# A change to a kernel

A Trainium2 kernel in raw Bass. Each change is traced through the code before it is run; then its result is given, and at the end why.

## The inputs

From the reference program:

~~~python
kernel_name = 'mk_adaln_ffn_d4_seqx_r4_18e123'
~~~

The reference program's inputs, by name, type and shape:

~~~text
x: float32 [8, 512, 256]
cond_1024: float32 [8, 256]
L0_cond_Wz: float32 [512, 256]
L0_cond_bz: float32 [256]
L0_cond_Wr: float32 [512, 256]
L0_cond_br: float32 [256]
L0_cond_Wh: float32 [512, 256]
L0_cond_bh: float32 [256]
L0_cond_Wp: float32 [256, 256]
L0_cond_bp: float32 [256]
L0_ffn_gate_w: float32 [256, 8]
L0_ffn_gate_b: float32 [8]
L0_ffn_w1: float32 [8, 256, 1024]
L0_ffn_b1: float32 [8, 1024]
L0_ffn_w2: float32 [8, 1024, 256]
L0_ffn_b2: float32 [8, 256]
L1_cond_router_W: float32 [512, 8]
L1_cond_router_bias: float32 [8]
L1_cond_w1: float32 [256, 512]
L1_cond_w3: float32 [256, 512]
L1_cond_w2: float32 [512, 256]
L1_cond_W1e: float32 [8, 256, 256]
L1_cond_W2e: float32 [8, 256, 256]
L1_ffn_w1: float32 [8, 256, 128]
L1_ffn_b1: float32 [8, 128]
L1_ffn_w2: float32 [8, 128, 256]
L1_ffn_b2: float32 [8, 256]
L1_ffn_centroids: float32 [8, 256]
L1_ffn_w_route: float32 [8, 256]
L2_cond_conv_b: float32 [256]
L2_cond_Wp: float32 [256, 128]
L2_cond_bp: float32 [128]
L2_cond_Ws: float32 [256, 64]
L2_cond_bs: float32 [64]
L2_cond_A_log: float32 [64]
L2_cond_dt_log: float32 [64]
L2_cond_Wo: float32 [64, 256]
L2_cond_bo: float32 [256]
L2_ffn_wf: float32 [256, 256]
L2_ffn_uf: float32 [256, 256]
L2_ffn_bf: float32 [256]
L2_ffn_wi: float32 [256, 256]
L2_ffn_ui: float32 [256, 256]
L2_ffn_bi: float32 [256]
L2_ffn_wc: float32 [256, 256]
L2_ffn_uc: float32 [256, 256]
L2_ffn_bc: float32 [256]
L2_ffn_wo: float32 [256, 256]
L2_ffn_uo: float32 [256, 256]
L2_ffn_bo: float32 [256]
L2_ffn_in_c: float32 [256]
L3_cond_weight: float32 [256, 256]
L3_ffn_w_router: float32 [256]
L3_ffn_W1: float32 [256, 1024]
L3_ffn_b1: float32 [1024]
L3_ffn_W2: float32 [1024, 256]
L3_ffn_b2: float32 [256]
~~~

## The kernel

This version passes the check below. Parts that the changes do not touch are left out, as marked.

~~~python
from contextlib import ExitStack
import numpy as np
import concourse.bass as bass
from concourse import mybir
F32 = mybir.dt.float32
F16 = mybir.dt.float16
U32 = mybir.dt.uint32
ALU = mybir.AluOpType
ACT = mybir.ActivationFunctionType
AX_X = mybir.AxisListType.X
P = 128
B, T, D = 8, 512, 256
KD = D // P
NTOK = B * T
STEPS = 16
TURNS = T // STEPS
CHUNK = 4
HSCALE = 256.0
WSCALE = 256.0
GSCALE = HSCALE * WSCALE
E = 8
RING = 4
TILE = 512
NTILE = NTOK // TILE
NSUB = TILE // P
# ... lines 26 to 29 left out
NBLK = NTOK // P
# ... lines 31 to 33 left out
NMAX = NTOK // ET
SIDE = (NET - NET // 2, NET // 2)
MW = 16
RW = MW + D
# ... lines 38 to 40 left out
GRING = 4
TOPK3 = T // 2
NS = 64
def build_program(nc, t, out):
    ctx = ExitStack()
    with ctx:
        def sb(name, shape, dt=F32):
            return ctx.enter_context(nc.sbuf_tensor(name, shape, dt))
        def sem(name):
            return ctx.enter_context(nc.semaphore(name))
        XT = sb("XT", [P, KD, NTOK])
        HT = sb("HT", [P, KD, NTOK])
        WA = sb("WA", [P, 8192])
        WB = sb("WB", [P, 11264])
        GB = sb("GB", [P, 8192])
        ident = sb("ident", [P, P])
        ones = sb("ones", [P, P])
        RL = 17
        row_ops = sb("row_ops", [RL, 4 * D])
# ... lines 60 to 66 stand in the diff
        part_row = sb("part_row", [2, 2])
        hid = sb("hid", [P, RING, TILE])
        hidf = hid[:].rearrange("p r c -> p (r c)")
# ... lines 70 to 75 left out
        XW = 2 * ES * RW
# ... lines 77 to 82 left out
        row_out0 = GB[:, 5120:5120 + GRING * 2 * RW].rearrange("p (n c d) -> p n c d", n=GRING, c=2)
        row_out1 = GB[:, 2816:2816 + 2 * NSUB * 2 * RW].rearrange("p (n s c d) -> p n s c d", n=2, s=NSUB, c=2)
        ZW = E * 2 * RW
        zeros = WA[:, 0:ZW]
# ... lines 87 to 89 left out
        bias_unit = WA[0:2, ZW + 3072:ZW + 3072 + STEPS * B // 2].bitcast(F16)
        strict = sb("strict", [P, P])
        gk = sb("gk", [P, 2, NBLK])
        slots = sb("slots", [P, 2, NBLK], U32)
        slots1 = sb("slots1", [P, 2, NSUB, 2], U32)
        dest_turn = sb("dest_turn", [P, NBLK, 2])
# ... lines 96 to 185 left out
        srow = GB[:, 0:1024].rearrange("p (n c) -> p n c", n=2)
        smask = GB[:, 1024:1536].rearrange("p (s c) -> p s c", s=NSUB)
        beats = GB[:, 1536:2560].bitcast(F16).rearrange("p (s c) -> p s c", s=NSUB)
        ties = GB[:, 2560:2816].bitcast(F16).rearrange("p (s c) -> p s c", s=NSUB)
        first_row = GB[:, 2816:2820]
        rank = GB[:, 2820:2824]
        pick = GB[:, 2824:2828]
        xrow3 = WA[:, 0:1024].rearrange("p (n s d) -> p n s d", n=2, s=ES)
        hrow = WA[:, 5120:6144].rearrange("p (n d) -> p n d", n=GRING)
        b3_row = WA[:, 3648:3904]
        back = GB[:].rearrange("p (b d) -> p b d", d=D)
# ... lines 197 to 199 left out
        gdram = nc.dram_tensor("gates", [NTILE, E, TILE], F32, kind="Internal").ap()
        unscale = sb("unscale", [P, STEPS // 2, KD, B])
        hist = GB[:, 8192 - STEPS * 2 * KD * B:8192].rearrange("p (s j) -> p s j", s=STEPS)
# ... lines 203 to 211 left out
        gate_z = sb("gate_z", [P, KD * B])
        keep = sb("keep", [P, KD * B])
        mix_times = sb("mix_times", [P, 2 * KD * B])
# ... lines 215 to 226 stand in the diff
        rh_part, rh_full = sem("rh_part"), sem("rh_full")
        h_part, h_full = sem("h_part"), sem("h_full")
        e_part, e_full = sem("e_part"), sem("e_full")
        keep_ready, mix_ready = sem("keep_ready"), sem("mix_ready")
        hist_copied = sem("hist_copied")
        vc, ac = sem("vector_link"), sem("scalar_link")
        prefer_ready = sem("prefer_ready")
# ... lines 234 to 243 left out
        moved = [sem(f"rows_moved{i}") for i in range(GRING)]
# ... lines 245 to 284 left out
        MOVED = 32 * NBLK // GRING
        SENT = NSUB * 2 * 16
        ROWS3 = 2 * NET
        BLK3 = 2 * NBLK
        TURNED3 = NBLK + 2 * NTILE
# ... lines 290 to 292 left out
        def cols(j, n=TILE):
            return bass.ds(j * TILE, n)
        def cols_of(b):
            return bass.ds(b * P, P)
        class Link:
            def __init__(self, eng, link_sem):
                self.eng, self.sem, self.n = eng, link_sem, 0
            def __call__(self, ins):
# ... lines 301 to 326 stand in the diff
                one = bass.ds(e, 1)
                sp.dma_start(w0_up[i], t["L0_ffn_w1"].rearrange("e (k p) f -> p e k f", p=P)[:, one]).then_inc(w0_loaded[i], 16)
# ... lines 329 to 345 left out
            for i, (name, n) in enumerate((("L2_cond_A_log", NS), ("L2_cond_dt_log", NS), ("L2_cond_bp", 2 * NS), ("L2_cond_bs", NS))):
                column(small_all[0:n, i:i + 1], col(name, 0, n)).then_inc(w2s_loaded, 16)
            for g, name in enumerate(("bf", "bi", "bc", "bo")):
# ... lines 349 to 352 left out
            sp.wait_ge(prefer_ready, 2 * E + 7)
            for dst, name in ((wsh1, "w1"), (wsh3, "w3"), (wsh2, "w2")):
                sp.dma_start(dst, t["L1_cond_" + name].rearrange("(k p) f -> p k f", p=P)).then_inc(w1_loaded, 16)
            for l in range(2):
                chunks = xg[l][0:E * CAP].rearrange("(e c p n) d -> c p e (n d)", e=E, p=P, n=2)
                for c in range(NMAX):
                    sp.dma_start(chunks[c], zeros.rearrange("p (e q) -> p e q", e=E)).then_inc(xg_zeroed[l], 16)
                sp.dma_start(xg[l][E * CAP:].rearrange("(p n) d -> p (n d)", p=P), zeros[:, 0:2 * RW]).then_inc(xg_zeroed[l], 16)
            for c in range(2):
                sp.dma_start(picked_out.rearrange("(c p n) d -> c p (n d)", c=2, p=P)[c], zeros[:, 0:NTOK // 2 * D // P]).then_inc(xg_zeroed[1], 16)
            def load_rows(l, i, n):
                at = sp.value_load(etab[0:1, 1, bass.ds(n, 1)], min_val=0, max_val=E * NMAX)
                sp.dma_start(xrow[:, i], xg[l].rearrange("(n s p) d -> p n s d", p=P, s=ES)[:, bass.ds(at, 1)]).then_inc(xrow_loaded[i], 16)
# ... lines 366 to 444 left out
            def store_batch(j):
                sp.wait_ge(out_rows, j + 1)
                for k in range(KD):
                    sp.dma_start(orows[:, j, k], HT[:, k, j * TILE:(j + 1) * TILE]).then_inc(stored, 16)
            for j in range(B):
                for q in range(GRING):
# ... lines 451 to 456 left out
            for j in range(B - 4, B):
                store_batch(j)
# ... lines 459 to 466 stand in the diff
            nc.gpsimd.iota(dest_row[:], [[P, NBLK], [NTOK, 2]], base=YFIRST, channel_multiplier=1,
                           allow_small_or_imprecise_dtypes=True).then_inc(const_ready, 1)
            nc.gpsimd.iota(dest_turn[:], [[STEPS, NBLK], [NTOK, 2]], base=YFIRST, channel_multiplier=0,
                           allow_small_or_imprecise_dtypes=True).then_inc(const_ready, 1)
            nc.gpsimd.iota(dest_first[:], [[-B, 1 + STEPS]], base=B, channel_multiplier=1,
                           allow_small_or_imprecise_dtypes=True).then_inc(const_ready, 1)
            nc.gpsimd.iota(pad_row[:], [[ET, NET], [P, ES]], base=0, channel_multiplier=1,
                           allow_small_or_imprecise_dtypes=True).then_inc(const_ready, 1)
            nc.gpsimd.iota(tile_no[:], [[1, NET]], base=0, channel_multiplier=0,
# ... lines 476 to 485 stand in the diff
                nc.gpsimd.memset(region[:, e:e + 1], float(e * CAP)).then_inc(prefer_ready, 1)
            nc.gpsimd.memset(unscale[:], 1.0 / HSCALE).then_inc(prefer_ready, 1)
# ... lines 488 to 503 stand in the diff
                pool.wait_ge(row_ready, b + 1)
                for c in range(2):
                    nc.gpsimd.indirect_dma_start(xg[0], bass.IndirectOffsetOnAxis(ap=slots[:, c, b:b + 1], axis=0),
                                                 row_out0[:, q, c], None).then_inc(moved[q], 16)
            def history(it, half):
                n = STEPS // 2
                made = hist[:, half * n:(half + 1) * n].rearrange("p s (k b two) -> p s k b two", k=KD, two=2)[:, :, :, :, 1]
                if it >= 2:
                    pool.wait_ge(row_psum, it - 1)
# ... lines 513 to 520 stand in the diff
                    pool.wait_ge(xg_zeroed[0], ZEROED[0])
                    for b in range(GRING - 1):
                        scatter_block(b)
                if it > GRING:
                    scatter_block(it - 2)
                for half in range(2):
                    history(it, half)
            for b in range(TURNS - 2, NBLK):
                scatter_block(b)
            def store_tile(l, n, x):
# ... lines 531 to 534 left out
                for s in range(ES):
                    nc.gpsimd.indirect_dma_start(yg, bass.IndirectOffsetOnAxis(ap=y_dest[:, x, s:s + 1], axis=0),
# ... lines 537 to 542 left out
            for j in range(NTILE):
                pool.wait_ge(slots_ready, NBLK + j + 1)
                for s in range(NSUB):
                    pool.wait_ge(row_ready, NBLK + j * NSUB + s + 1)
                    for c in range(2):
                        nc.gpsimd.indirect_dma_start(xg[1], bass.IndirectOffsetOnAxis(ap=slots1[:, j % 2, s, c:c + 1], axis=0),
# ... lines 549 to 551 left out
            nc.gpsimd.memset(ssm_y1[NS:NS + 1], 1.0).then_inc(prefer_ready, 1)
            pool.sem_inc(o2_added, 4)
            with pool.Fori(0, NTILE // 2) as j2:
                for i in range(2):
                    for m in range(KD):
                        n = j2 * 4 + i * 2 + m
                        pool.wait_ge(o2_tanh, n + 1)
                        x_t = XT[:, m, cols(j2 * 2 + i)]
                        nc.gpsimd.tensor_tensor(x_t, x_t, y2[:, i, m], ALU.add).then_inc(o2_added, 1)
            pool.wait_ge(o2_added, 2 * B + 4)
            for b in range(NBLK):
                pool.wait_ge(ranked, b // NSUB + 1)
                pool.wait_ge(row_ready, BLK3 + b // 2 + 1)
                nc.gpsimd.indirect_dma_start(picked_rows, bass.IndirectOffsetOnAxis(ap=slots[:, 0, b:b + 1], axis=0),
                                             hrow[:, b % GRING], None).then_inc(moved[b % GRING], 16)
            picked = picked_out.rearrange("(b n s p) d -> p b n s d", b=B, s=ES, p=P)
            for j in range(B):
# ... lines 569 to 571 left out
                for b in range(j * NSUB, (j + 1) * NSUB):
                    nc.gpsimd.indirect_dma_start(back[:, b], None, picked_out,
                                                 bass.IndirectOffsetOnAxis(ap=slots[:, 0, b:b + 1], axis=0)
# ... lines 575 to 585 stand in the diff
                return x[:].rearrange("p (k b) -> p k b", k=KD)
            def both(x):
                return x.rearrange("p (a d) -> p a d", a=1).to_broadcast([P, 2, D])
            def block_rows(b, bank):
                q = b % GRING
                act.wait_ge(row_psum, b + 1)
                if b >= GRING:
                    act.wait_ge(moved[q], 32 * (b // GRING))
                nc.scalar.copy(row_out0[:, q, :, MW:], both(bank)).then_inc(row_ready, 1)
# ... lines 595 to 600 stand in the diff
                    act.wait_ge(r_psum, n)
                    nc.scalar.activation(flat(gate_r), gate_in(r_bank, s), ACT.Tanh, scale=0.5 / GSCALE).then_inc(r_ready, 1)
                    act.wait_ge(z_psum, n)
# ... lines 604 to 609 stand in the diff
                        block_gate(it - 1)
                    if (s + 1) % CHUNK == 0:
                        q = s // CHUNK
                        act.wait_ge(p_psum, it * (STEPS // CHUNK) + q + 1)
                        pin = p_bank[:, 0:KD * (STEPS // CHUNK) * B].rearrange("p (m c) -> p m c", m=KD)
                        nc.scalar.activation(flat(entry), pin[:, :, q * B:(q + 1) * B], ACT.Tanh, scale=1.0 / GSCALE).then_inc(p_ready, 1)
            for it in range(TURNS):
                gru_turn(it, *banks[it % 2 * 4:it % 2 * 4 + 4])
            block_rows(NBLK - 1, banks[1][:, 0:D])
            block_gate(NBLK - 1)
            link = Link(act, ac)
            def hidden(S, n, count, func, bias, done):
                act.wait_ge(S["up_psum"], count + 1)
                act.wait_ge(S["hid_used"], count + 1)
                nc.scalar.activation(hid[:, n], banks[n][:], func, bias=bias).then_inc(S[done], 1)
# ... lines 625 to 627 left out
            act.sem_inc(ffn[0]["hid_ready"], RING)
            S = ffn[0]
            def hidden_tile(i, n2):
                act.wait_ge(w0_loaded[i], n2 * 64 + 64)
                for f in range(F0):
# ... lines 633 to 635 left out
                    nc.scalar.activation(hid0[:, f], banks[f % RING][:, 0:ET], ACT.Gelu, bias=b0_up[:, i, f:f + 1]
# ... lines 637 to 646 left out
            def rows_out(j, s):
                act.wait_ge(row_psum, NBLK + 2 * j + s // 2 + 1)
                if j >= 2:
                    act.wait_ge(sent[j % 2], j // 2 * SENT)
                nc.scalar.copy(row_out1[:, j % 2, s, :, MW:], both(banks[6][:, s % 2 * D:(s % 2 + 1) * D])).then_inc(row_ready, 1)
            def score_tanh(j):
                act.wait_ge(score_in, NBLK + j + 1)
# ... lines 654 to 671 left out
            def copy_up(i, expert):
                nc.scalar.copy(w1_up[i], w1e[:, expert]).then_inc(up_copied, 1)
            def copy_down(i, expert):
                nc.scalar.copy(w1_down[i], w2e[:, expert]).then_inc(down_copied, 1)
# ... lines 676 to 699 left out
            def square(j):
                act.wait_ge(x_added, NTILE + j + 1)
                if j:
                    act.wait_ge(logit_psum, NBLK + NTILE + j)
# ... lines 704 to 706 left out
            def logits_copy(j):
                act.wait_ge(logit_psum, NBLK + NTILE + j + 1)
                if j:
                    act.wait_ge(logit_turned, j)
                nc.scalar.copy(gate_logitT, banks[7][0:RL]).then_inc(logitT_ready, 1)
# ... lines 712 to 717 left out
            def gates_copy(j):
# ... lines 719 to 721 left out
                nc.scalar.copy(gT[:, j % 2], banks[6][0:NSUB * E, 0:P]).then_inc(gT_ready, 1)
# ... lines 723 to 752 left out
            nc.scalar.activation(small2[:, 5:7], small2[:, 5:7], ACT.Ln, bias=1.0).then_inc(softplus_log, 1)
            for g in range(4):
                act.wait_ge(wz_psum, g + 1)
                nc.scalar.copy(wz[:, g], banks[g][0:NS + 1, 0:D]).then_inc(wz_ready, 1)
            for h in range(2):
                for j in range(h * HB, (h + 1) * HB):
                    c = slice(j * TILE, (j + 1) * TILE)
                    bank = banks[j % 4 * 2]
                    act.wait_ge(p2_psum, j * 2 + 1)
                    nc.scalar.activation(ssm_b[:, c], bank[0:NS], ACT.Identity, bias=small_all[0:NS, 2:3]).then_inc(ssm_taken[0], 1)
                    nc.scalar.activation(ssm_c[:, c], bank[NS:2 * NS], ACT.Tanh, bias=small_all[NS:2 * NS, 2:3]).then_inc(ssm_taken[0], 1)
# ... lines 764 to 767 left out
                nc.scalar.activation(ssm[:, c], ssm[:, c], ACT.Ln, bias=1.0).then_inc(softplus_log, 1)
            act.wait_ge(cell_ready, 2)
            act.sem_inc(gate2_ready, 6)
# ... lines 771 to 778 left out
            for m in range(KD):
                act.wait_ge(cpart_psum, m + 1)
                nc.scalar.activation(cpart[:, m], banks[6 + m][:], ACT.Identity, bias=gb2[:, 3, m:m + 1]).then_inc(cpart_ready, 1)
# ... lines 782 to 789 left out
            act.sem_inc(c3_ready, 2)
            with act.Fori(0, B // 4) as j4:
                for j, m in ((j4 * 4 + x, m) for x in range(4) for m in range(KD)):
                    act.wait_ge(c3_psum, j * 2 + m + 1 + 4)
                    nc.scalar.activation(HT[:, m, cols(j)], banks[m][:], ACT.Identity, scale=d3[:, m, bass.ds(j, 1)]).then_inc(c3_ready, 1)
            def take_scores(j):
# ... lines 796 to 798 left out
                nc.scalar.copy(srow[:, j % 2], banks[6][:]).then_inc(s3_row, 1)
            take_scores(0)
            for j in range(B):
# ... lines 802 to 807 left out
                for h in range(2):
# ... lines 809 to 812 left out
                    nc.scalar.copy(hrow[:, 2 * h:2 * h + 2].rearrange("p n d -> p (n d)"), banks[h][:]).then_inc(row_ready, 1)
                for k in range(KD):
                    act.wait_ge(base_psum, 2 * j + k + 1)
                    nc.scalar.copy(HT[:, k, j * TILE:(j + 1) * TILE], banks[4 + k][:]).then_inc(base_ready, 1)
            S = ffn[3]
            act.sem_inc(S["hid_ready"], RING)
            with act.Fori(0, B // 4) as j4:
                for j, f in ((j4 * 4 + x, f) for x in range(4) for f in range(F3)):
                    act.wait_ge(S["up_psum"], j * F3 + f + 1)
                    act.wait_ge(S["hid_used"], j * F3 + f + 1)
                    nc.scalar.activation(hid0[:, f], banks[f % RING][:, 0:ET], ACT.Gelu_apprx_tanh, bias=b3_up[:, f:f + 1]
                                         ).then_inc(S["hid_ready"], 1)
# ... lines 825 to 844 stand in the diff
                nc.vector.scalar_tensor_tensor(wpart[:, g, 1], wraw[:, g], wscale(g), wpart[:, g, 0], ALU.mult, ALU.subtract
                                               ).then_inc(wsplit, 1)
# ... lines 847 to 862 left out
            def route_block(b, logit_bank, rank_bank, total_bank):
                q = b % GRING
# ... lines 865 to 894 left out
                if b >= GRING:
                    dve.wait_ge(moved[q], 32 * (b // GRING))
# ... lines 897 to 908 left out
                for c, mask in enumerate((r_mask1, r_mask2)):
# ... lines 910 to 923 left out
            def route_turn(it):
                bank = banks[it % 2 * 4 + 3]
                return route_block(it - 1, bank[:, 64:64 + E], bank[:, 72:72 + E], bank[:, 80:80 + E])
            ROUTE_AT = {4: 3, 5: 3, 6: 3, 7: 3, 8: 1, 12: 1, 14: 3, 15: 3}
            NP = STEPS // CHUNK
# ... lines 929 to 935 stand in the diff
            link(V.tensor_scalar(dest_first[:, 0:1], dest_first[:, 0:1], float(-B), float(T), ALU.add, ALU.mult))
            link(V.scalar_tensor_tensor(dest_first[:, 0:1], dest_first[:, 1:2], 1.0 - B * T, dest_first[:, 0:1], ALU.mult, ALU.add))
# ... lines 938 to 940 left out
            for it in range(TURNS):
                if it:
                    routes.append(route_turn(it))
                for s in range(STEPS):
                    n = it * STEPS + s
# ... lines 946 to 954 left out
                    dve.wait_ge(keep_ready, n + 1)
                    nc.vector.tensor_tensor(odd(mix_plus[:]), keep[:], h, ALU.mult).then_inc(mix_ready, 1)
# ... lines 957 to 963 stand in the diff
                    nc.vector.tensor_tensor(h_low[:], odd(hist[:, s]), odd(h_high[:]), ALU.subtract).then_inc(h_part, 1)
                    if (s + 1) % CHUNK == 0:
# ... lines 966 to 969 left out
                    if it:
                        for _ in range(ROUTE_AT.get(s, 0)):
# ... lines 972 to 974 left out
            for _ in route_block(NBLK - 1, banks[0][:, 0:E], banks[2][:, 0:E], banks[3][:, 0:E]):
# ... lines 976 to 1004 left out
            dve.wait_ge(ranks_taken, NBLK)
# ... lines 1006 to 1026 left out
            dve.sem_inc(S["out_free"], 1)
# ... lines 1028 to 1053 left out
            def expert_tiles(l):
                take_rows(l, 0, 0)
                first = 4 if l == 0 else 0
# ... lines 1057 to 1079 left out
            dve.sem_inc(S["out_free"], 1)
            dve.sem_inc(S["hid_ready"], RING)
# ... lines 1082 to 1089 left out
            def shared_out(j):
# ... lines 1091 to 1095 left out
                dve.sem_inc(ffn[1]["out_done"], 1)
            wide = lambda x: x.to_broadcast([P, NSUB, E])
            def choose(j):
                dve.wait_ge(logit_psum, NBLK + j + 1)
# ... lines 1100 to 1102 left out
                dve.wait_ge(score_th, NBLK + j + 1)
# ... lines 1104 to 1107 left out
                dve.wait_ge(masks_ready, NBLK + j + 1)
# ... lines 1109 to 1126 left out
            def place(j):
                dve.wait_ge(prefix_psum, NBLK + j + 1)
                V.tensor_tensor(q_pos, banks[7][:, 64:64 + NSUB * E].rearrange("p (s e) -> p s e", e=E),
                                region[:].rearrange("p (a e) -> p a e", a=1).to_broadcast([P, NSUB, E]), ALU.add).then_inc(ranks_taken, 1)
                dve.wait_ge(ranks_taken, NBLK + j + 1)
# ... lines 1132 to 1143 left out
            for j in range(NTILE):
# ... lines 1145 to 1151 left out
                else:
                    dve.wait_ge(prefix_psum, NBLK + NTILE + 1)
# ... lines 1154 to 1175 left out
            def gates(j):
# ... lines 1177 to 1182 left out
            dve.sem_inc(S["out_free"], 1)
            dve.sem_inc(S["hid_ready"], RING)
# ... lines 1185 to 1209 left out
            def mixture_tile(j):
# ... lines 1211 to 1233 left out
                dve.sem_inc(S["out_done"], 1)
# ... lines 1235 to 1288 left out
            dve.sem_inc(o2_sum, 4)
# ... lines 1290 to 1306 left out
            with dve.Fori(0, B // 2) as j2:
                for i in range(2):
                    j = j2 * 2 + i
                    dve.wait_ge(c3_psum, j * 2 + 2)
                    for k in range(KD):
                        V.tensor_scalar(hid[:, 2 * i + k], XT[:, k, cols(j)], ys3[:, k, bass.ds(j, 1)], None, ALU.mult).then_inc(xs3_ready, 1)
            link(V.memset(first_row, -float(TILE)))
            def compare(j):
                row = srow[:, j % 2]
                dve.wait_ge(s3_row, j + 1)
                for s in range(NSUB):
                    V.tensor_tensor(smask[:, s], row[:, s * P:(s + 1) * P], ident[:], ALU.mult).then_inc(own, 1)
# ... lines 1319 to 1323 left out
                V.tensor_tensor(x_t, x_t, HT[:, :, j * TILE:(j + 1) * TILE], ALU.add).then_inc(xh_sum, 1)
# ... lines 1325 to 1347 left out
            dve.sem_inc(S["out_free"], 1)
            dve.wait_ge(xgT_psum, ROWS3 + 1)
            V.tensor_copy(flat(xgT[:, 0]), banks[6][:]).then_inc(xgT_ready, 1)
            def finish_batch(j):
                for q in range(NSUB):
                    dve.wait_ge(moved[q], MOVED3 + 16 * B + 16 * (j + 1))
                    at = HT[:, q // 2, j * TILE + q % 2 * D:j * TILE + (q % 2 + 1) * D]
                    b = j * NSUB + q
                    ins = V.scalar_tensor_tensor(at, back[:, b], gk[:, 0, b:b + 1], at, ALU.mult, ALU.add)
# ... lines 1357 to 1368 left out
                if j:
                    finish_batch(j - 1)
# ... lines 1371 to 1391 stand in the diff
            def projections(it, r_bank, z_bank, c_bank, p_bank):
                gate_banks = (r_bank, z_bank, c_bank, p_bank)
                def bias(g, m):
                    w = W if g < 3 else NP * B
                    nc.tensor.matmul(gate_banks[g][:, m * w:(m + 1) * w], gbias_part[:, g, m * P:(m + 1) * P], bias_unit[:, 0:w],
                                     start=m == 0, stop=False, skip_group_check=True)
                def inputs(g, m, k):
                    nc.tensor.matmul(gate_banks[g][:, m * W:(m + 1) * W], wx[:, g, k, m * P:(m + 1) * P],
                                     xview[:, k, bass.ds(it * STEPS, STEPS)], start=False, stop=False, skip_group_check=True)
                return bias, inputs
            def recur(bank, g, width, s, part, wait):
                for a in range(2):
                    if wait:
                        wait(a)
                    for m in range(KD):
                        for k in range(KD):
                            for w in range(2 - a):
                                last = nc.tensor.matmul(bank[:, m * width + s * B:m * width + (s + 1) * B],
                                                        wpart[:, g, w, k, m * P:(m + 1) * P],
                                                        part[a][:, k * B:(k + 1) * B],
                                                        start=False, stop=True, skip_group_check=True)
# ... lines 1413 to 1419 stand in the diff
                if k == KD - 1:
                    i.then_inc(logit_psum, 1)
            def block_turn(b, o, k, first):
                if k == 0 and not first:
                    pe.wait_ge(logits_taken, b + 1)
                i = nc.tensor.matmul(o[:, k * P:(k + 1) * P], hturn[:, b % 2, k], ident[:],
                                     start=first and k == 0, stop=k == KD - 1, is_transpose=True, skip_group_check=True)
                if k == KD - 1:
                    i.then_inc(row_psum, 1)
            def block_ranks(b, o, w, first):
                if w is strict:
                    pe.wait_ge(masks_ready, b + 1)
                    if not first:
                        pe.wait_ge(row_ready, b + 1)
# ... lines 1434 to 1442 stand in the diff
                        inputs(g, m, k)
                if it:
                    b = it - 1
                    if s in (2, 3):
                        block_logits(b, p_bank[:, 64:64 + E], s - 2, False)
                    if s in (6, 7):
                        block_turn(b, p_bank[:, 128:128 + D], s - 6, False)
                    if s == 12:
# ... lines 1451 to 1462 stand in the diff
                        wait = lambda a: pe.wait_ge(e_part, (it * NP + s // CHUNK) * 2 + a + 1)
                    else:
                        wait = lambda a: pe.wait_ge(h_part, (n - 1) * 2 + a + 1)
# ... lines 1466 to 1472 stand in the diff
                        if it and s == 11:
                            pe.wait_ge(row_ready, it)
                        recur(gates[3], 3, NP * B, s // CHUNK, h_parts,
# ... lines 1476 to 1487 stand in the diff
            pe.wait_ge(p_ready, TURNS * NP + 1)
            b = NBLK - 1
# ... lines 1490 to 1498 left out
            for k in range(KD):
                nc.tensor.transpose(banks[7][:, k * 2 * E:k * 2 * E + E], cent[:, half_of(k)], ident[0:E, 0:E])
                last = nc.tensor.transpose(banks[7][:, k * 2 * E + E:(k + 1) * 2 * E], route[:, half_of(k)], ident[0:E, 0:E])
# ... lines 1502 to 1508 left out
            pe.sem_inc(S["hid_used"], F0)
            def turn_tile(l, i, n2):
                pe.wait_ge(xrow_loaded[i], (l * SIDE[i] + n2) * 16 + 16)
                for k in range(KD):
                    for s in range(ES):
                        last = nc.tensor.transpose(banks[6][:, k * ET + s * P:k * ET + (s + 1) * P], xrow[:, i, s, MW + k * P:MW + (k + 1) * P], ident[:])
# ... lines 1515 to 1542 left out
            def turn_pair(l, j):
                pe.wait_ge(pair_summed, l * NTILE + j + 1)
                if l == 0 and j:
                    pe.wait_ge(row_ready, NBLK + j * NSUB)
                    pe.wait_ge(ranks_taken, NBLK + j)
# ... lines 1548 to 1554 left out
            def turn_rows(j, h):
                if h == 0:
                    pe.wait_ge(x_added, j + 1)
                else:
                    pe.wait_ge(row_ready, NBLK + j * NSUB + 2)
# ... lines 1560 to 1570 left out
            def ranks(j):
                pe.wait_ge(masks_ready, NBLK + j + 1)
# ... lines 1573 to 1579 left out
                nc.tensor.matmul(o, ones[:], q_total.rearrange("p (a e) -> p a e", a=1).to_broadcast([P, NSUB, E]),
                                 start=False, stop=True, skip_group_check=True).then_inc(prefix_psum, 1)
# ... lines 1582 to 1587 left out
            pe.sem_inc(S["hid_used"], RING)
# ... lines 1589 to 1668 left out
            def turn_gates(j):
                pe.wait_ge(gates_ready, j + 1)
                pe.wait_ge(x_added, NTILE + j + 1)
                nc.tensor.transpose(banks[6][0:NSUB * E, 0:P], g_w[:, j % 2].rearrange("p e s -> p (e s)"), ident[:]).then_inc(gT_psum, 1)
            S = ffn[2]
            pe.sem_inc(S["hid_used"], RING)
# ... lines 1675 to 1753 left out
            pe.wait_ge(prefer_ready, 2 * E + 8)
# ... lines 1755 to 1792 left out
            pe.sem_inc(c3_psum, 4)
# ... lines 1794 to 1817 left out
            for j in range(B):
                if j + 1 < B:
                    scores(j + 1)
                for h in range(2):
                    if j:
                        pe.wait_ge(row_ready, BLK3 + 2 * j + h - 1)
                    turn_batch(j, HT, h, banks[h]).then_inc(row_psum, 1)
                pe.wait_ge(xh_sum, j + 1)
                for h in range(2):
                    if j:
                        pe.wait_ge(base_ready, 2 * j + h - 1)
                    turn_batch(j, XT, h, banks[4 + h]).then_inc(base_psum, 1)
# ... lines 1830 to 1839 left out
            pe.sem_inc(S["hid_used"], F3)
# ... lines 1841 to 1882 left out
~~~

## The check

Each version is built for the chip and then run in the instruction-level simulator with its race detector on. The run must end, and the outputs must be finite and agree with the reference within bounds. A version can fail by a data race, a semaphore race, a deadlock, NaN or inf, wrong values, a read of memory that it has not written, or a refusal by the build. The simulator fills memory that was never written with NaN and refuses most reads of bytes that still belong to an earlier tile.

## Change 1, to the kernel above

~~~diff
--- before.py
+++ after.py
@@ -60,7 +60,7 @@
         condrow = row_ops[0:B, 0:D]
         condT = sb("condT", [P, KD, B])
         banks = [ctx.enter_context(nc.psum_tensor(f"bank{i}", [P, 512], F32)) for i in range(8)]
-        xstage = GB[:].rearrange("p (n s d) -> p n s d", n=B, s=NSUB)
+        xstage = HT[:].rearrange("p k c -> p (k c)").rearrange("p (n s d) -> p n s d", n=B, s=NSUB)
         wx = WB[:, 0:1536].rearrange("p (g k m) -> p g k m", g=3, k=KD)
         wraw = WB[:, 1536:3584].rearrange("p (g k m) -> p g k m", g=4, k=KD)
         wpart = WB[:, 4096:6144].bitcast(F16).rearrange("p (g n k m) -> p g n k m", g=4, n=2, k=KD)
@@ -215,12 +215,13 @@
         mix_plus = sb("mix_plus", [P, 2 * KD * B])
         const_ready = sem("const_ready")
         x_loaded = [sem(f"x_loaded{i}") for i in range(B // 2)]
-        xT_psum = [sem(f"xT_psum{k}") for k in range(KD)]
-        xT_copied = [sem(f"xT_copied{k}") for k in range(KD)]
+        x_rest = sem("x_rest")
+        xT_psum = sem("xT_psum")
+        xT_copied = sem("xT_copied")
         gru_w_loaded = sem("gru_w_loaded")
         gru_b_loaded = sem("gru_b_loaded")
         row_made = sem("row_made")
-        wsplit, wsplit_high = sem("wsplit"), sem("wsplit_high")
+        wsplit, wsplit_high, wx_scaled = sem("wsplit"), sem("wsplit_high"), sem("wx_scaled")
         condT_psum = sem("condT_psum")
         r_psum, z_psum, c_psum, p_psum = (sem(f"{n}_psum") for n in "rzcp")
         r_ready, z_ready, c_ready, p_ready = (sem(f"{n}_ready") for n in "rzcp")
@@ -301,26 +302,20 @@
                 ins.then_inc(self.sem, 1)
                 self.n += 1
                 self.eng.wait_ge(self.sem, self.n)
-        NSPLIT = 4 + 3 + 1
+        NSPLIT = 4 + 1
+        XFIRST = B // 2
+        XTURNS = NBLK - B - 1
         wscale = lambda g: WSCALE / (2 if g == 2 else 1)
         block = ctx.enter_context(nc.Block())
         @block.sync
         def _(sp):
             xrows = t["x"].rearrange("b (s p) d -> p b s d", p=P)
-            def load_x(j):
-                sp.dma_start(xstage[:, j], xrows[:, j]).then_inc(x_loaded[j // 2], 16)
+            for j in range(B):
+                sp.dma_start(xstage[:, j, 0], xrows[:, j, 0]).then_inc(x_loaded[j // 2], 16)
             for g, n in enumerate(("br", "bz", "bh", "bp")):
                 sp.dma_start(gbias[:, g], t["L0_cond_" + n].rearrange("(a m) -> a m", a=1).partition_broadcast(2)).then_inc(gru_b_loaded, 16)
-            for j in range(B // 2):
-                load_x(j)
-            sp.dma_start(condrow, t["cond_1024"]).then_inc(gru_w_loaded, 16)
-            for g, n in enumerate(("Wr", "Wz", "Wh")):
-                w = t["L0_cond_" + n].rearrange("(k p) m -> p k m", p=P)
-                sp.dma_start(wx[:, g], w[:, 0:KD]).then_inc(gru_w_loaded, 16)
-                sp.dma_start(wraw[:, g], w[:, KD:]).then_inc(gru_w_loaded, 16)
-            sp.dma_start(wraw[:, 3], t["L0_cond_Wp"].rearrange("(k p) m -> p k m", p=P)).then_inc(gru_w_loaded, 16)
-            for j in range(B // 2, B):
-                load_x(j)
+            for j in range(B):
+                sp.dma_start(xstage[:, j, 1:], xrows[:, j, 1:]).then_inc(x_rest, 16)
             def column(dst, src):
                 return sp.dma_start(dst, src, allow_slow_non_contiguous=True)
             def load_expert(i, e):
@@ -459,8 +454,14 @@
             sp.wait_ge(stored, B * KD * 16)
         @block.gpsimd
         def _(pool):
+            nc.gpsimd.memset(ident[:], 0.0).then_inc(row_made, 1)
             nc.gpsimd.memset(part_row[:, 0:1], 0.0).then_inc(row_made, 1)
             nc.gpsimd.memset(part_row[:, 1:2], 1.0).then_inc(row_made, 1)
+            pool.wait_ge(row_made, 3)
+            nc.gpsimd.affine_select(out=ident[:], in_=ident[:], compare_op=ALU.not_equal, fill=1.0, base=0,
+                                    pattern=[[-1, P]], channel_multiplier=1).then_inc(row_made, 1)
+            nc.gpsimd.memset(part_row[0:1, 0:1], 1.0).then_inc(row_made, 1)
+            nc.gpsimd.memset(part_row[0:1, 1:2], 0.0).then_inc(row_made, 1)
             nc.gpsimd.memset(bias_unit, WSCALE).then_inc(const_ready, 1)
             nc.gpsimd.memset(mix_times[:], 0.0).then_inc(const_ready, 1)
             nc.gpsimd.memset(ones16[:], 1.0).then_inc(const_ready, 1)
@@ -476,10 +477,6 @@
                            allow_small_or_imprecise_dtypes=True).then_inc(const_ready, 1)
             nc.gpsimd.iota(tile_first[:], [[ET, NMAX]], base=0, channel_multiplier=0,
                            allow_small_or_imprecise_dtypes=True).then_inc(const_ready, 1)
-            pool.wait_ge(row_made, 2)
-            nc.gpsimd.memset(part_row[0:1, 0:1], 1.0).then_inc(row_made, 1)
-            nc.gpsimd.memset(part_row[0:1, 1:2], 0.0).then_inc(row_made, 1)
-            nc.gpsimd.memset(ident[:], 0.0).then_inc(row_made, 1)
             nc.gpsimd.memset(ones[:], 1.0).then_inc(const_ready, 1)
             for e in range(E):
                 nc.gpsimd.memset(prefer[:, e:e + 1], float(E - e)).then_inc(prefer_ready, 1)
@@ -488,16 +485,11 @@
             nc.gpsimd.memset(rw[:, 2], 0.0).then_inc(prefer_ready, 1)
             nc.gpsimd.memset(rsq[:], 0.0).then_inc(prefer_ready, 1)
             nc.gpsimd.memset(strict[:], 1.0).then_inc(prefer_ready, 1)
-            nc.gpsimd.memset(zeros, 0.0).then_inc(prefer_ready, 1)
-            pool.wait_ge(prefer_ready, 2 * E + 5)
+            pool.wait_ge(prefer_ready, 2 * E + 4)
             nc.gpsimd.affine_select(out=strict[:], in_=strict[:], compare_op=ALU.is_gt, fill=0.0, base=0,
                                     pattern=[[1, P]], channel_multiplier=-1).then_inc(prefer_ready, 1)
             nc.gpsimd.memset(rsq[:, :, RL - 1:RL], 1.0).then_inc(prefer_ready, 1)
-            pool.wait_ge(row_made, 5)
-            nc.gpsimd.affine_select(out=ident[:], in_=ident[:], compare_op=ALU.not_equal, fill=1.0, base=0,
-                                    pattern=[[-1, P]], channel_multiplier=1).then_inc(const_ready, 1)
-            pool.sem_inc(hist_copied, 2)
-            hview = HT[:].rearrange("p k (b t) -> p t k b", b=B)
+            nc.gpsimd.memset(zeros, 0.0).then_inc(prefer_ready, 1)
             def scatter_block(b):
                 q = b % GRING
                 pool.wait_ge(slots_ready, b + 1)
@@ -513,8 +505,8 @@
                 pool.wait_ge(h_full, it * STEPS + (half + 1) * n)
                 nc.gpsimd.tensor_tensor(hturn[:, it % 2].rearrange("p k (s b) -> p s k b", b=B)[:, half * n:(half + 1) * n], made, unscale[:],
                                         ALU.mult).then_inc(hist_copied, 1)
-                nc.gpsimd.tensor_tensor(hview[:, it * STEPS + half * n:it * STEPS + (half + 1) * n], made, unscale[:],
-                                        ALU.mult).then_inc(hist_copied, 1)
+            nc.gpsimd.memset(GB[:, 2816:5120 + GRING * 2 * RW], 0.0).then_inc(const_ready, 1)
+            pool.wait_ge(const_ready, 11)
             pool.sem_inc(hist_copied, 2)
             for it in range(TURNS):
                 if it == GRING + 1:
@@ -575,11 +567,17 @@
                                                  ).then_inc(moved[b % GRING], 16)
         @block.scalar
         def _(act):
+            for g, n in enumerate(("Wr", "Wz", "Wh")):
+                w = t["L0_cond_" + n].rearrange("(k p) m -> p k m", p=P)
+                nc.scalar.dma_start(wx[:, g], w[:, 0:KD]).then_inc(gru_w_loaded, 16)
+                nc.scalar.dma_start(wraw[:, g], w[:, KD:]).then_inc(gru_w_loaded, 16)
+            nc.scalar.dma_start(wraw[:, 3], t["L0_cond_Wp"].rearrange("(k p) m -> p k m", p=P)).then_inc(gru_w_loaded, 16)
+            nc.scalar.dma_start(condrow, t["cond_1024"]).then_inc(gru_w_loaded, 16)
             act.wait_ge(gru_w_loaded, 8 * 16)
+            for g in range(3):
+                nc.scalar.mul(wx[:, g], wx[:, g], GSCALE).then_inc(wx_scaled, 1)
             for g in range(4):
                 nc.scalar.mul(wpart[:, g, 0], wraw[:, g], wscale(g)).then_inc(wsplit_high, 1)
-            for g in range(3):
-                nc.scalar.mul(wx[:, g], wx[:, g], GSCALE).then_inc(wsplit, 1)
             def gate_in(b, s):
                 return b[:, 0:2 * STEPS * B].rearrange("p (m c) -> p m c", m=KD)[:, :, s * B:(s + 1) * B]
             def flat(x):
@@ -595,6 +593,10 @@
             def block_gate(b):
                 act.wait_ge(score_in, b + 1)
                 nc.scalar.activation(r_t, r_d, ACT.Tanh, scale=0.5).then_inc(score_th, 1)
+            xblocks = XT[:].rearrange("p k (b s c) -> p k b s c", b=B, s=NSUB)
+            def copy_x(q, turned):
+                act.wait_ge(xT_psum, XFIRST + q - B + 1)
+                nc.scalar.copy(xblocks[:, :, q % B, q // B], turned.rearrange("p (k c) -> p k c", k=KD)).then_inc(xT_copied, 1)
             def gru_turn(it, r_bank, z_bank, c_bank, p_bank):
                 for s in range(STEPS):
                     n = it * STEPS + s + 1
@@ -604,6 +606,10 @@
                     nc.scalar.activation(flat(gate_z), gate_in(z_bank, s), ACT.Tanh, scale=0.5 / GSCALE).then_inc(z_ready, 1)
                     act.wait_ge(c_psum, n)
                     nc.scalar.activation(even(mix_plus[:]).rearrange("p (k b) -> p k b", k=KD), gate_in(c_bank, s), ACT.Tanh, scale=1.0 / GSCALE).then_inc(c_ready, 1)
+                    if it == 0 and s == 6:
+                        copy_x(B, banks[7][:, 0:2 * P])
+                    if it < XTURNS and s == 14:
+                        copy_x(it + B + 1, banks[4 - it % 2 * 4][:, 256:256 + 2 * P])
                     if it and s == 8:
                         block_rows(it - 1, p_bank[:, 128:128 + D])
                     if it and s == 11:
@@ -825,20 +831,19 @@
         @block.vector
         def _(dve):
             link = Link(dve, vc)
-            for k in range(KD):
-                dve.sem_inc(xT_copied[k], 1)
             dve.wait_ge(gru_b_loaded, 4 * 16)
-            dve.wait_ge(row_made, 4)
+            dve.wait_ge(row_made, 6)
             link(nc.vector.tensor_scalar(gbias, gbias, HSCALE, None, ALU.mult))
             link(nc.vector.tensor_copy(gbias_hi, gbias))
             link(nc.vector.tensor_tensor(gbias_rest, gbias, gbias_hi, ALU.subtract))
             link(nc.vector.tensor_scalar(gbias_rest, gbias_rest, part_row[:, 1:2], None, ALU.mult))
             nc.vector.scalar_tensor_tensor(gbias_part, gbias_hi, part_row[:, 0:1], gbias_rest, ALU.mult, ALU.add
                                            ).then_inc(wsplit, 1)
-            with dve.Fori(0, B) as j:
-                for k in range(KD):
-                    dve.wait_ge(xT_psum[k], j + 1)
-                    nc.vector.tensor_copy(XT[:, k, bass.ds(j * T, T)], banks[4 + k][:]).then_inc(xT_copied[k], 1)
+            xblocks = XT[:].rearrange("p k (b s c) -> p k b s c", b=B, s=NSUB)
+            for q in range(XFIRST):
+                dve.wait_ge(xT_psum, q + 1)
+                nc.vector.tensor_copy(xblocks[:, :, 2 * q:2 * q + 2, 0], banks[4 + q][:].rearrange("p (k b c) -> p k b c", k=KD, b=2)
+                                      ).then_inc(xT_copied, 1)
             dve.wait_ge(gru_w_loaded, 8 * 16)
             for g in range(4):
                 dve.wait_ge(wsplit_high, g + 1)
@@ -929,7 +934,7 @@
             split_entry(1)
             dve.wait_ge(rw_loaded, 9 * 16)
             dve.wait_ge(prefer_ready, 2 * E + 7)
-            dve.wait_ge(const_ready, 11)
+            dve.wait_ge(const_ready, 10)
             link(V.tensor_copy(r_base[:], region[:]))
             link(V.tensor_scalar(dest_first[:, 2:], dest_first[:, 2:], 0.0, None, ALU.is_ge))
             link(V.tensor_reduce(dest_first[:, 1:2], dest_first[:, 2:], AX_X, ALU.add))
@@ -957,7 +962,7 @@
                     dve.wait_ge(c_ready, n + 1)
                     dve.wait_ge(mix_ready, n + 1)
                     if s % (STEPS // 2) == 0:
-                        dve.wait_ge(hist_copied, (it * 2 + 1 + s // (STEPS // 2)) * 2)
+                        dve.wait_ge(hist_copied, it * 2 + 1 + s // (STEPS // 2))
                     nc.vector.tensor_tensor_scan(h_high[:], mix_times[:], mix_plus[:], 0.0, ALU.mult, ALU.add).then_inc(h_part, 1)
                     nc.vector.tensor_tensor_scan(hist[:, s], mix_times[:], mix_plus[:], 0.0, ALU.mult, ALU.add).then_inc(h_full, 1)
                     dve.wait_ge(h_full, n + 1)
@@ -1371,21 +1376,20 @@
             finish_batch(B - 1)
         @block.tensor
         def _(pe):
-            pe.wait_ge(const_ready, 11)
-            for j in range(B):
-                pe.wait_ge(x_loaded[j // 2], 2 * 16)
+            pe.wait_ge(row_made, 4)
+            for q in range(XFIRST):
+                pe.wait_ge(x_loaded[q], 2 * 16)
                 for k in range(KD):
-                    pe.wait_ge(xT_copied[k], j + 1)
-                    for s in range(NSUB):
-                        last = nc.tensor.transpose(banks[4 + k][:, s * P:(s + 1) * P], xstage[:, j, s, k * P:(k + 1) * P], ident[:])
-                    last.then_inc(xT_psum[k], 1)
+                    for b in range(2):
+                        at = (k * 2 + b) * P
+                        last = nc.tensor.transpose(banks[4 + q][:, at:at + P], xstage[:, 2 * q + b, 0, k * P:(k + 1) * P], ident[:])
+                last.then_inc(xT_psum, 1)
             pe.wait_ge(gru_w_loaded, 8 * 16)
+            pe.wait_ge(xT_copied, XFIRST)
             for k in range(KD):
                 last = nc.tensor.transpose(banks[6][:, k * B:(k + 1) * B], condrow[:, k * P:(k + 1) * P], ident[0:B, 0:B])
             last.then_inc(condT_psum, 1)
-            for k in range(KD):
-                pe.wait_ge(xT_copied[k], B + 1)
-            pe.wait_ge(wsplit, NSPLIT)
+            pe.wait_ge(const_ready, 10)
             xview = XT[:].rearrange("p k (b t) -> p k t b", b=B)
             NP = STEPS // CHUNK
             W = STEPS * B
@@ -1413,7 +1417,7 @@
                 return last
             def block_logits(b, o, k, first):
                 if k == 0:
-                    pe.wait_ge(hist_copied, 4 * b + 8)
+                    pe.wait_ge(hist_copied, 2 * b + 4)
                     pe.wait_ge(rw_loaded, 9 * 16)
                 i = nc.tensor.matmul(o, hturn[:, b % 2, k], rw[:, 0, k, 0:E],
                                      start=first and k == 0, stop=k == KD - 1, skip_group_check=True)
@@ -1434,9 +1438,17 @@
                 i = nc.tensor.matmul(o, w[:], r_w, start=first, stop=True, skip_group_check=True)
                 if w is ones:
                     i.then_inc(prefix_psum, 1)
-            def beside_step(it, s, bias, inputs, p_bank):
+            def turn_x(q, k, bank, o, first):
+                pe.wait_ge(x_rest, B * 16)
+                i = nc.tensor.matmul(bank[:, o + k * P:o + (k + 1) * P], xstage[:, q % B, q // B, k * P:(k + 1) * P], ident[:],
+                                     start=first, stop=True, is_transpose=True, skip_group_check=True)
+                if k == KD - 1:
+                    i.then_inc(xT_psum, 1)
+            def beside_step(it, s, bias, inputs, p_bank, x_bank):
+                if it == 0 and s == STEPS - 1:
+                    pe.wait_ge(xT_copied, XFIRST + 1)
                 if it + 1 < TURNS:
-                    for g, m in {0: ((0, 0), (0, 1)), 2: ((1, 0),), 3: ((1, 1),), 6: ((2, 0),), 7: ((2, 1),), 12: ((3, 0),), 13: ((3, 1),)}.get(s, ()):
+                    for g, m in {0: ((0, 0), (0, 1)), 2: ((1, 0),), 3: ((1, 1),), 6: ((2, 0),), 7: ((2, 1),), 15: ((3, 0), (3, 1))}.get(s, ()):
                         bias(g, m)
                     for g, m, k in {1: ((0, 0, 0),), 4: ((0, 1, 0),), 5: ((0, 1, 1),), 8: ((1, 0, 1),), 9: ((1, 1, 0),), 10: ((1, 1, 1),),
                                     11: ((2, 0, 0),), 14: ((2, 1, 0),)}.get(s, ()):
@@ -1451,12 +1463,18 @@
                         block_ranks(b, p_bank[:, 72:72 + E], strict, False)
                     if s == 13:
                         block_ranks(b, p_bank[:, 80:80 + E], ones, False)
+                if it < XTURNS and s in (12, 13):
+                    turn_x(it + B + 1, s - 12, x_bank, 256, False)
+                if it == 0 and s in (4, 5):
+                    turn_x(B, s - 4, banks[7], 0, s == 4)
             def beside_chunk(it, s, inputs):
                 if it + 1 < TURNS:
                     inputs(*{3: (0, 0, 1), 7: (1, 0, 0), 11: (2, 0, 1), 15: (2, 1, 1)}[s])
             def gru_turn(it, gates, next_gates):
                 bias, inputs = projections((it + 1) & (TURNS - 1), *next_gates)
                 h_parts, rh_parts = (odd(h_high[:]), h_low[:]), (rhpart[:, 0], rhpart[:, 1])
+                if it:
+                    pe.wait_ge(xT_copied, XFIRST + 1 + min(it, XTURNS))
                 for s in range(STEPS):
                     n = it * STEPS + s
                     if s % CHUNK == 0:
@@ -1466,7 +1484,7 @@
                     recur(gates[0], 0, W, s, h_parts, wait).then_inc(r_psum, 1)
                     recur(gates[1], 1, W, s, h_parts, None).then_inc(z_psum, 1)
                     recur(gates[2], 2, W, s, rh_parts, lambda a: pe.wait_ge(rh_part, n * 2 + a + 1)).then_inc(c_psum, 1)
-                    beside_step(it, s, bias, inputs, gates[3])
+                    beside_step(it, s, bias, inputs, gates[3], next_gates[0])
                     if (s + 1) % CHUNK == 0:
                         if it and s == STEPS - 1:
                             pe.wait_ge(ranks_taken, it)
@@ -1476,12 +1494,16 @@
                               lambda a: pe.wait_ge(h_part, n * 2 + a + 1)).then_inc(p_psum, 1)
                         beside_chunk(it, s, inputs)
             bias, inputs = projections(0, *banks[0:4])
+            pe.wait_ge(wsplit, 1)
             for g in range(4):
+                if g < 3:
+                    pe.wait_ge(wx_scaled, g + 1)
                 for m in range(KD):
                     bias(g, m)
                     if g < 3:
                         for k in range(KD):
                             inputs(g, m, k)
+            pe.wait_ge(wsplit, NSPLIT)
             for it in range(TURNS):
                 a = it % 2 * 4
                 gru_turn(it, banks[a:a + 4], banks[4 - a:8 - a])
~~~

### Trace

1. Hunks in order.
- `xstage` moves from GB to HT (8192 fp32 per partition, same shape).
- Semaphores: `x_rest`, single `xT_psum` and `xT_copied`, new `wx_scaled`.
- SP: `NSPLIT` 5, `XFIRST` 4, `XTURNS` 32-8-1 = 23; sub-block 0 of each batch loads on `x_loaded[j//2]`, sub-blocks 1 to 3 on `x_rest`; weight loads leave SP.
- Pool head: `ident` memset and select move first; `row_made` now reaches 6.
- Pool: old `part_row` and `ident` lines removed.
- Pool: `zeros` memset moves after the `prefer_ready` wait (2E+4); one `const_ready` and one `sem_inc(hist_copied, 2)` removed.
- Pool: the `hview` write into HT removed; new memset of GB[2816:7296] on `const_ready`.
- ACT: eight weight DMAs, `wx` scaling on `wx_scaled`, `copy_x` from banks 7, 4, 0.
- DVE: `row_made` 6, four copies from banks 4 to 7, `const_ready` 10, halved `hist_copied`.
- PE: four transpose groups, `const_ready` 10, halved `hist_copied`, `turn_x`, bias of gate 3 moves to s = 15, new waits on `xT_copied`, `wsplit`, `wx_scaled`.

2. `row_made`. Three memsets give 3 and `pool.wait_ge(row_made, 3)` holds the pool until all are done. After that wait three increments follow with no wait between them: the `affine_select` on `ident` and two `part_row` memsets. PE waits `row_made, 4` and then reads `ident`. Can 4 be met by a `part_row` memset? The Trainium skill, GPSIMD Engine Reference, says an instruction completes when all eight cores have finished it, and that each core starts the next instruction only after its own share of the previous one; idle cores still answer. So completion of a memset implies each core passed the select, and value 4 follows the select. The page warns about cross-core reads between consecutive pool instructions; none exists here, since `ident` and `part_row` were settled by the wait for 3. DVE's 6 is the full count.

3. `const_ready` counts. Old increments: bias_unit, mix_times, ones16 (3), iotas dest_row, dest_turn, dest_first, pad_row, tile_no, tile_first (9), `ones` (10), `ident` select (11). Old waits of 11 were the total. New: the same ten, then the GB memset is 11. DVE and PE wait 10, which covers the ten constants; the pool waits 11.

4. `prefer_ready`. Before the wait: 2E loop memsets, unscale, rw, rsq, strict = 2E+4, matching. Then select, rsq column, zeros = 2E+7, the value SP waits for before DMAing `zeros`. The total is unchanged.

5. The new GB memset covers columns 2816 to 5120+4·2·272 = 7296. `hist` starts at 8192-16·2·2·8 = 7680, so no overlap. `row_out0` (5120 to 7296) and `row_out1` (2816 to 2816+4352 = 7168) lie inside. Who writes them next? ACT `block_rows` waits `row_psum`, which follows PE work behind `hist_copied`. The pool's `sem_inc(hist_copied, 2)` comes after `pool.wait_ge(const_ready, 11)`, and DVE's first scan waits `hist_copied` ≥ 1, so everything in the recurrence follows the memset. GB formerly got its first values from the x loads; the memset now fills the MW columns the scatters send. Columns 0 to 2816 and 7296 to 7680 are no longer pre-written; `srow`, `smask` and `back` are written by printed lines before use, most other readers are left out.

6. `hist_copied`. Start 2; history(it, half) brings it to 2+2it+half+1. DVE at (it, s=0) waits 2it+1, at s=8 waits 2it+2. Overwriting hist half 0 in turn it needs history(it-1, 0), value 2it+1: exact. Half 1 needs history(it-1, 1), value 2it+2: exact. At it=0, s=0 the wait is for 1 while the value jumps 0 to 2 in a single increment, so only one increment meets it. PE `2*b+4` equals history(b, 1). For b=31: 66, the total.

7. HT. The pool no longer writes h into HT. HT now holds staged x, so any later reader expecting h would get finite wrong values; routing reads `hturn`. Printed readers of HT come after ACT's `HT[:, m, cols(j)]` writes; the middle lines are left out. The later writes follow PE's last `turn_x` through the recurrence chain.

8. First transposes. Group q writes banks[4+q], four 128-column pieces, one increment; `xT_psum` reaches 4. DVE copies each to XT sub-block 0 of batches 2q, 2q+1, layout "k b c" matching `at = (k*2+b)*P`. The condT transpose into bank 6 waits `xT_copied, 4`. All four increments come from DVE; ACT's first comes after PE's s=5.

9. `turn_x(8)` at it=0, s=4,5 writes bank 7 columns 0 to 256; `xT_psum` becomes 5, and `copy_x(8)` waits 4+8-8+1 = 5. Bank 7 is turn 1's p_bank; its bias now sits at s=15 behind `xT_copied, 5`. Closed by that wait. Bank 7's later `cent` transposes come after the loop.

10. `turn_x(it+9)` at s=12,13 writes next_gates[0] columns 256 to 512: bank 4 for it=0, bank 0 for it=1, matching `banks[4 - it % 2 * 4]`. `xT_psum` reaches it+6, and `copy_x` waits 4+it+9-8+1 = it+6. The last is it=22, q=31: batch 7, sub-block 3. Accumulation bits: bias(0,0) at s=0 has start, which the Trainium skill, PSUM, says clears bits of the whole bank, so start=False overwrites columns 256 to 512; the r gate uses columns 0 to 256 and keeps its bits.

11. Bank conflict on the x bank. ACT reads it at s=14. PE writes to that bank in the same turn: bias s=0, inputs s=1,4,5, chunk s=3, turn_x s=12,13; at s=14, 15 only gates 2 and 3. The next PE write is turn it+1's recur, behind `xT_copied` ≥ 5+min(it+1, 23), which is exactly copy of turn it (value it+6). ACT's earlier r reads of that bank (turn it-1, s=15) precede through `rh_part`. The reverse hazard, PE's next turn_x into that bank two turns later, is behind the same wait.

12. XT readiness for `inputs`. Turn it computes inputs for turn it+1, tokens 16(it+1) onward. Sub-block 1 is first read during it=7, needing q=8..15; q=15 is copied in turn 6 and waited at the start of turn 7 (5+7 = 12 = 4+8 copies). Sub-block 2 at it=15 needs q=23, turn 14; value 20 = 4+16. Sub-block 3 at it=23 needs q=31; value 28. Exact. ACT's XT writes in turn 7 touch sub-block 2, disjoint from the reads.

13. Bias of gate 3 at s=15 clears the next p_bank. Its earlier readers from turn it-1: `block_rows`, routing, entry tanh; ordered by `row_ready` at s=11 and by chains that held for s=12, and s=15 is later. The first recur into that bank comes in turn it+1, s=3, after the bias in queue order.

14. Start-up waits. `wsplit` is now DVE only: gbias_part is 1, four parts make 5. `wx_scaled` g+1 guards `wx[:, g]`. ACT DMAs without cast are legal, eight of 16 give 128. `bias_unit` is covered by `const_ready` 10. `x_rest` waits the full 128. Deadlock? `turn_x(8)` needs only SP loads; ACT's copy at s=6 follows PE s=5; PE's s=15 wait follows ACT s=6. No cycle appears. `bias_unit` starts at ZW+3072, clear of `zeros`.

15. Weighing. No printed line gives a certain fault. The riskiest new access is ACT's `copy_x` read of the next r bank beside PE's matmuls, closed by `pe.wait_ge(xT_copied, XFIRST + 1 + min(it, XTURNS))`. Lesser risks are the wait for 4 on `row_made` and unseen readers of HT or unwritten GB. The forecast is a pass.

Verdict before the run: it passes the check (chance of passing: 66 in 100).

### Result

The version passed the check. It also gave the right result on a Trainium2 chip.

## Why change 1 passed

A near version read memory that it had not written, or went out of bounds:

~~~text
RuntimeError: Attempt to read data for sbuf tensor GB (id: 10) accessed memory that's partially uninitialized
~~~

From that version to this one:

~~~diff
--- before.py
+++ after.py
@@ -506,4 +506,6 @@
                 nc.gpsimd.tensor_tensor(hturn[:, it % 2].rearrange("p k (s b) -> p s k b", b=B)[:, half * n:(half + 1) * n], made, unscale[:],
                                         ALU.mult).then_inc(hist_copied, 1)
+            nc.gpsimd.memset(GB[:, 2816:5120 + GRING * 2 * RW], 0.0).then_inc(const_ready, 1)
+            pool.wait_ge(const_ready, 11)
             pool.sem_inc(hist_copied, 2)
             for it in range(TURNS):
~~~

The exposed place was GB. In the kernel before the change, `xstage` was `GB[:]`, so the x loads wrote all 8·4·256 = 8192 columns and left no byte unwritten. Moving `xstage` to HT removes that fill.

A row of `row_out0` is RW = 16 + 256 = 272 wide. ACT writes only `row_out0[:, q, :, MW:]`, while `scatter_block` sends the whole `row_out0[:, q, c]`. `row_out1` is copied the same way. The writers of header columns 0 and 1 are left out; the other 14 have no writer of their own but the new memset.

The near version lacks `nc.gpsimd.memset(GB[:, 2816:5120 + GRING * 2 * RW], 0.0)`, and its message reports a read of GB that is "partially uninitialized". The reader is likely the indirect scatter of a row whose header is only partly written; the message names the tensor, not the instruction.

The deciding rule fits the message: every byte of the SBUF rows that a DMA sends must have been written, header columns included. The memset covers columns 2816 to 7296, which hold `row_out1` (2816 to 7168) and `row_out0` (5120 to 7296). `pool.wait_ge(const_ready, 11)` stands before `pool.sem_inc(hist_copied, 2)`, so the memset completes before the first scan and before the row copies that depend on it. The near version on a chip: not run.

The trace in hindsight. Step 5 decided it: it saw that GB lost its fill from the x loads and that the memset covers both row buffers. One phrase there is false: "everything in the recurrence follows the memset". PE's three `recur` calls at it=0, s=0 and ACT's tanh up to `c_ready` = 1 do not depend on `hist_copied`; only the first scan and what depends on it follow. Step 15 called `copy_x` the riskiest access and ranked GB lower, though GB is where the near version failed.

Steps 5, 7 and 13 rested on left-out lines. The result settles their doubts about unseen readers of GB and HT, and the wait for 4 on `row_made` raised no race.

To carry over. When a staging view moves off a shared buffer that it used to fill completely, list every later read of that buffer that is wider than its writers, such as a whole row with header columns. Check that a fill covers those columns and completes before the row's own writes.
